# A change to a kernel

A Trainium2 kernel in raw Bass for eight cores. Each change is traced through the code before it is run; then its result is given, and at the end why.

## The inputs

From the reference program:

~~~python
kernel_name = 'mk_seq_postln_d1_jaxref_r8_8a362b'
~~~

The reference program's inputs, by name, type and shape, before any split over the cores:

~~~text
L0_attn_x: float32 [16, 512, 128]
L0_attn_Wq: float32 [128, 128]
L0_attn_bq: float32 [128]
L0_attn_Wk: float32 [128, 128]
L0_attn_bk: float32 [128]
L0_attn_Wv: float32 [128, 128]
L0_attn_bv: float32 [128]
L0_attn_Wo: float32 [128, 128]
L0_attn_bo: float32 [128]
L0_attn_Wks: float32 [128]
L0_attn_bks: float32 []
L0_ffn_gate_w: float32 [8, 128]
L0_ffn_w1: float32 [8, 128, 128]
L0_ffn_w2: float32 [8, 128, 128]
L0_ffn_w3: float32 [8, 128, 128]
L0_ffn_w1s: float32 [1, 128, 128]
L0_ffn_w2s: float32 [1, 128, 128]
L0_ffn_w3s: float32 [1, 128, 128]
~~~

## The kernel

This version passes the check below. Parts that the changes do not touch are left out, as marked.

~~~python
from contextlib import ExitStack
import numpy as np
import concourse.bass as bass
from concourse import mybir
ALU = mybir.AluOpType
ACT = mybir.ActivationFunctionType
F32 = mybir.dt.float32
BF16 = mybir.dt.bfloat16
F32R = mybir.dt.float32r
AX_X = mybir.AxisListType.X
CORES = 8
P = 128
BATCH, T, C = 16, 512, 128
SEQS = BATCH // CORES
HEADS = 16
HS = C // HEADS
KEEP = 64
QB = 64
NBLK = T // QB
NCAND = NBLK - 1
TURNS = SEQS * NBLK
EXPERTS = 8
NE = EXPERTS + 1
HIDDEN = 128
TILES = T // P
UNITS = 2
UT = SEQS * TILES // UNITS
UTOK = UT * P
SCALE = 1.0 / HS ** 0.5
EPS = 1e-5
MASKED = -1e30
KVS = 2 * C + 1
HALVES = 2
GRP = 4
SLOTS = HEADS // GRP
PER_BANK = HEADS // HALVES
PAIRS = PER_BANK // 2
VW = C + HS
VRING = 3
KRING = 3
SHARED = EXPERTS
ORDER = [SHARED] + list(range(EXPERTS))
N_UP = UNITS * NE
BIG = -MASKED
CONST_PARTS = [("ident", P), ("before", P), ("slot", KEEP), ("times", QB), ("head", SLOTS)]
BF16_PARTS = ["ident_bf", "negid_bf", "seen_bf", "future_bf", "minus_same_bf", "mask0"]
LATE_PARTS = [("lower8", EXPERTS * EXPERTS)]
def pairs_of_bf16(a):
    words = np.ascontiguousarray(a, np.float32).view(np.uint32)
    return ((words + 0x8000) >> 16).astype(np.uint16).view(np.float32)
# ... lines 51 to 70 left out
def post_ln_layer(nc, x, x_t, wq_t, bq, w_kvs, b_kvs, wo_t, bo, gate_t, w1, w3, w2, consts, out):
    gate_dram = nc.dram_tensor("gate_dram", (UNITS, EXPERTS, UTOK), F32, kind="Internal").ap()
    with ExitStack() as ctx:
        def sb(name, shape, dt=F32):
            return ctx.enter_context(nc.sbuf_tensor(name, shape, dt))
        def bank(name):
            return ctx.enter_context(nc.psum_tensor(name, [P, 512], F32))
        def sem(name):
            return ctx.enter_context(nc.semaphore(name))
# ... lines 80 to 127 left out
        perm = sb("perm", [P, KEEP])
        mask = sb("mask", [P, SEQS, NCAND, P], BF16)
        rowmax = sb("rowmax", [P, 2, HALVES, PAIRS])
        maxmask = sb("maxmask", [P, 2, HALVES, PAIRS, P], BF16)
# ... lines 132 to 179 left out
        y_out = sem("y_out")
        q_done, kv_done, tp_done, count_done = sem("q_done"), sem("kv_done"), sem("tp_done"), sem("count_done")
        a_done, b_done, o_done, y_done = sem("a_done"), sem("b_done"), sem("o_done"), sem("y_done")
        tiles_done = sem("tiles_done")
# ... lines 184 to 197 left out
        perm_ready, mask_ready, max_ready = sem("perm_ready"), sem("mask_ready"), sem("max_ready")
# ... lines 199 to 208 left out
        N_WEIGHTS = 4
        GROUP = P // GRP
        GROUP_ROWS = [slice(GROUP * g, GROUP * (g + 1)) for g in range(GRP)]
        FIRST = 2
        SPREAD = 16 * SLOTS
        ZEROING = 3
        W_PIECE = NE // 3
        W_PIECES = [(w, slice(e, e + W_PIECE)) for w in range(2) for e in range(0, NE, W_PIECE)]
        W_HI_AT, W_LO_AT = 7, 8
        BY_POOL = (6,)
        N_WARM = 8
        def wait(eng, s, count):
            if count > 0:
                eng.wait_ge(s, count)
        def turn_of(i):
            return i % SEQS, i // SEQS
        def cand_of(k):
            return max(k, 1)
        def nth(s, c):
            return SEQS * (c - 1) + s + 1
        def by_head_dim(ap):
            return ap.rearrange("p (g s d) -> p g d s", g=GRP, s=SLOTS)
        def in_rows(ap):
            return ap.rearrange("p (g d s) -> p g d s", g=GRP, s=SLOTS)
        def slot_rows(h):
            return slice(h, P, SLOTS)
        def nth_tile(s, t):
            return SEQS * t + s + 1
        def place(s, t):
            half = TILES // UNITS
            return t // half, half * s + t % half
        def y_bank(s, t):
            return bank_o if (s, t) == (SEQS - 1, TILES - 1) else bank_m
        def mask_of(s, k):
            return mask0 if k == 0 else mask[:, s, k - 1, :]
        def banks_of(n):
            return bank_a if n % 2 == 0 else bank_b
        def x_of(n):
            return x1t[:, n // NE, :] if n % NE == 0 else xe[:, n % 2, :]
        block = ctx.enter_context(nc.Block())
        @block.sync
        def _(sp):
            sp.dma_start(xt_sb[:, 0, :], x_t[0]).then_inc(xt_in[0], 16)
            sp.dma_start(table[:, 0:n_early], consts[:, 0:n_early]).then_inc(table_in, 16)
            sp.dma_start(xt_sb[:, 1, :], x_t[1]).then_inc(xt_in[1], 16)
            sp.wait_ge(qbd_zeroed, ZEROING)
            for s in range(SEQS):
                sp.wait_ge(q_bf_ready, s + 1)
                for h in range(SLOTS):
                    sp.dma_start(qbd_bf[slot_rows(h), s, FIRST:NBLK, h, :],
                                 q_bf[slot_rows(h), s, FIRST * QB:T].rearrange("p (k q) -> p k q", q=QB)
                                 ).then_inc(spread_bf_in[s], 16)
                sp.wait_ge(q_lo_done, s + 1)
                for h in range(SLOTS):
                    sp.dma_start(qbd_hl[slot_rows(h), s, FIRST:NBLK, :, h, :].rearrange("p k v q -> p (k v) q").bitcast(F32),
                                 q_hl[slot_rows(h), s, FIRST:NBLK].rearrange("p k v q -> p (k v) q").bitcast(F32)
                                 ).then_inc(spread_hl_in[s], 16)
            for s in range(SEQS):
                sp.dma_start(xn_sb[:, s], x[s].rearrange("(t p) c -> p t c", p=P)).then_inc(xn_in, 16)
            sp.dma_start(bo_sb[:], bo.to_broadcast([P, C])).then_inc(bo_in, 16)
            sp.dma_start(wo_sb[:], wo_t).then_inc(wo_in, 16)
            sp.dma_start(table[:, n_early:], consts[:, n_early:]).then_inc(late_in, 16)
            for dst, src in [(gate_w[:], gate_t), (w_in[:, 0], w1), (w_in[:, 1], w3), (w2_sb[:], w2)]:
                sp.dma_start(dst, src).then_inc(weights_in, 16)
            for u in range(UNITS):
                sp.wait_ge(gate_rows_ready, u + 1)
                sp.dma_start(gate_dram[u], gate_rows[:]).then_inc(gate_out, 16)
                sp.wait_ge(gate_out, 16 * u + 16)
                if u == 0:
                    sp.wait_ge(w_lo_ready, len(W_PIECES))
                for e in range(EXPERTS):
                    sp.dma_start(gate_b[u][:, e, :], gate_dram[u, e].partition_broadcast(P)).then_inc(gate_in[u][e], 16)
            half = TILES // UNITS
            for u in range(UNITS):
                sp.wait_ge(y_ready, u + 1)
                for s in range(SEQS):
                    sp.dma_start(out[s].rearrange("(t p) c -> p t c", p=P)[:, half * u:half * (u + 1), :],
                                 y_sb[:, u, half * s:half * (s + 1), :]).then_inc(y_out, 16)
            sp.wait_ge(y_out, 16 * UNITS * SEQS)
        @block.gpsimd
        def _(pool):
            pool.memset(minus_half[:], -0.5).then_inc(half_set, 1)
            pool.memset(eps[:], EPS).then_inc(half_set, 1)
            pool.memset(too_many[:], -(KEEP - 0.5) * BIG).then_inc(half_set, 1)
            pool.memset(vals[:], 0.0).then_inc(vals_zeroed, 1)
            pool.memset(qbd_hl[:, 0, FIRST:NBLK].bitcast(F32), 0.0).then_inc(qbd_zeroed, 1)
            pool.memset(qbd_hl[:, 1, FIRST:NBLK - 3].bitcast(F32), 0.0).then_inc(qbd_zeroed, 1)
            pool.wait_ge(half_set, 3)
            pool.wait_ge(vals_zeroed, 1)
            def spread_lo(s):
                shape = [P, FIRST, SLOTS, QB]
                pool.wait_ge(q_lo_done, s + 1)
                pool.tensor_tensor(
                    qbd_hl[:, s, 0:FIRST, 1], q_hl[:, s, 0:FIRST, 1].unsqueeze(2).to_broadcast(shape),
                    tables["head"].unsqueeze(1).unsqueeze(3).to_broadcast(shape), ALU.mult).then_inc(qlo_ready, 1)
            def chosen(s, c):
                pool.wait_ge(beats_ready, nth(s, c))
                wait(pool, kv_done, nth(s, c) - 1 if c > 1 else s)
                pool.tensor_scalar(perm[:], tables["slot"], wins[:], None, ALU.is_equal).then_inc(perm_ready, 1)
            def max_less_mask(i):
                s, k = turn_of(i)
                if k > 0:
                    pool.wait_ge(mask_ready, nth(s, k))
                for g in range(HALVES):
                    pool.wait_ge(max_ready, HALVES * i + g + 1)
                    wait(pool, b_done, HALVES * (i - 2) + g + 1 if i > 1 else 0)
                    pool.tensor_tensor(maxmask[:, i % 2, g], rowmax[:, i % 2, g].unsqueeze(2).to_broadcast([P, PAIRS, P]),
                                       mask_of(s, k).unsqueeze(1).to_broadcast([P, PAIRS, P]), ALU.add).then_inc(maxmask_ready, 1)
            def spread_values(s, c):
                pool.wait_ge(kvs_ready, nth(s, c))
                wait(pool, o_done, SEQS * (c - VRING) + s + 1 if c > VRING else 0)
                pool.tensor_copy(
                    vals[:, s, c % VRING].rearrange("p (j w) -> p j w", w=VW)[:, :, 0:C].rearrange(
                        "p j (g m) -> p j g m", g=GRP)[:, :, :, 0:HS],
                    kvs[:, s, c % 2, C:2 * C].rearrange("p (g j i) -> p j g i", g=GRP, j=GRP)).then_inc(vals_ready, 1)
            def inverse_deviation(u, sets, moments_ready, per_unit, added, ready):
                pool.wait_ge(moments_ready, per_unit * (u + 1))
                if sets == 0:
                    wait(pool, x1_ready, u)
                pool.tensor_tensor(var[:, sets], mv[:, sets, :, 1], eps[:], ALU.add).then_inc(added, 1)
                pool.wait_ge(added, u + 1)
                pool.tensor_tensor(rstd[:, sets], var[:, sets], minus_half[:], ALU.pow).then_inc(ready, 1)
            def scale_x(n):
                u, e = n // NE, n % NE
                if e == 0:
                    return
                pool.wait_ge(gate_in[u][ORDER[e]], 16)
                wait(pool, x_lo_ready[n % 2], n // 2)
                pool.tensor_tensor(x_of(n), x1t[:, u, :], gate_b[u][:, ORDER[e], :], ALU.mult).then_inc(xe_ready, 1)
            def lower_x(n):
                pool.wait_ge(x_hi_ready, n + 1)
                pool.tensor_tensor(x_lo[:, n % 2, :], x_of(n), x_hi[:, n % 2, :], ALU.subtract).then_inc(x_lo_ready[n % 2], 1)
            pool.wait_ge(table_in, 16)
            for i in range(TURNS + 2):
                s, k = turn_of(i)
                if i < TURNS and k + 1 < NCAND:
                    chosen(s, k + 1)
                if i in (0, 1):
                    spread_values(i, 1)
                    spread_lo(i)
                if 1 <= i and turn_of(i - 1)[1] + 2 <= NCAND:
                    spread_values(turn_of(i - 1)[0], turn_of(i - 1)[1] + 2)
                if i == 12:
                    inverse_deviation(0, 0, mv_ready, UT, var_done, rstd_ready)
                if i < TURNS:
                    max_less_mask(i)
                if i in (4, 5):
                    pool.wait_ge(bo_in, 16)
                    pool.wait_ge(xn_in, 16 * SEQS)
                    pool.tensor_tensor(xn_sb[:, i - 4], xn_sb[:, i - 4], bo_sb[:].unsqueeze(1).to_broadcast([P, TILES, C]),
                                       ALU.add).then_inc(res_ready, 1)
                if 0 <= i - W_LO_AT < len(W_PIECES):
# ... lines 361 to 373 left out
        def _(pe):
            def mm(out_, lhs, rhs, start=True, stop=True):
                return pe.matmul(out_, lhs, rhs, start=start, stop=stop, skip_group_check=True)
            m_read = [kt_lo_ready, 0]
            def use_bank_m(reader, count_after):
                wait(pe, *m_read)
                m_read[:] = reader, count_after
            def turn_rows():
                pe.wait_ge(one_set, 1)
                pe.wait_ge(rows_in, 32)
                mm(bank_b[1][:, 0:KVS], ones_row[:], rows_in_sb[:, C:C + KVS]).then_inc(bias_done, 1)
                pe.wait_ge(bq_row_ready, 1)
                mm(bank_b[0][:, 0:1], bq_row[:], ones_row[:, 0:1]).then_inc(bq_done, 1)
            def queries(s):
                pe.wait_ge(xt_in[s], 16)
                wait(pe, q_lo_done, s)
                mm(bank_o[:], wq_sb[:], xt_sb[:, s, :]).then_inc(q_done, 1)
            def project(s, c):
                if c == 1:
                    pe.wait_ge(xt_in[s], 16)
                    mm(bank_kv[s][:, 0:KVS], xt_sb[:, s, 0:P], wkvs_sb[:]).then_inc(kv_done, 1)
                    return
                pe.wait_ge(mask_ready, nth(s, c - 1))
                mm(bank_kv[s][KEEP:P, 0:KVS], xt_sb[:, s, QB * c:QB * (c + 1)], wkvs_sb[:])
                pe.wait_ge(perm_ready, nth(s, c - 1))
                mm(bank_kv[s][0:KEEP, 0:KVS], perm[:], kvs[:, s, (c - 1) % 2, :]).then_inc(kv_done, 1)
            def turn(s, c):
                pe.wait_ge(kvs_ready, nth(s, c))
                pe.transpose(bank_kv[s][:, 3 * P:4 * P], kvs[:, s, c % 2, 2 * C:KVS].to_broadcast([P, P]), ident)
                use_bank_m(kt_lo_ready, nth(s, c))
                pe.transpose(bank_m[:, 0:P], kvs[:, s, c % 2, 0:C], ident).then_inc(tp_done, 1)
            def count(s, c):
                pe.wait_ge(beats_ready, nth(s, c))
                mm(bank_kv[s][:, 3 * P:4 * P], seen_bf, beats[:], stop=False)
                mm(bank_kv[s][:, 3 * P:4 * P], ident_bf, future_bf, start=False).then_inc(count_done, 1)
            def ready_for_a(i):
                s, k = turn_of(i)
                if k < FIRST:
                    pe.wait_ge(qbf_ready, s + 1)
                else:
                    pe.wait_ge(spread_bf_in[s], SPREAD)
                pe.wait_ge(kt_ready, nth(s, cand_of(k)))
                if k > 0:
                    pe.wait_ge(mask_ready, nth(s, k))
                wait(pe, max_ready, HALVES * i)
            def ready_for_b(i):
                s, k = turn_of(i)
                if k < FIRST:
                    pe.wait_ge(qhi_ready, s + 1)
                    pe.wait_ge(qlo_ready, s + 1)
                else:
                    pe.wait_ge(spread_hl_in[s], SPREAD)
                pe.wait_ge(kt_lo_ready, nth(s, cand_of(k)))
                wait(pe, exp_done, HALVES * i)
            def step_a(i, g, n, first):
                s, k = turn_of(i)
                rows, half = GROUP_ROWS[g], g // 2
                if n == 0:
                    return mm(bank_a[half][:], minus_same_bf[rows, :], mask_of(s, k)[rows, :].unsqueeze(1).to_broadcast([GROUP, PAIRS, P]),
                              start=first, stop=False)
                p = n - 1
                at_ = P * (2 * (g % 2) + p)
                return mm(bank_a[half][:, at_:at_ + P], qbd_bf[rows, s, k, 2 * p:2 * p + 2, :].rearrange("p h q -> p (h q)"),
                          kt_bf[rows, s, cand_of(k) % KRING, :], start=False, stop=not first)
            def step_b(i, g, n, first):
                s, k = turn_of(i)
                rows, half = GROUP_ROWS[g], g // 2
                k_, v = ((kt_hi, 0), (kt_hi, 1), (kt_lo, 0))[n]
                return mm(bank_b[half][:, SLOTS * QB * (g % 2):SLOTS * QB * (g % 2 + 1)], k_[rows, s, cand_of(k) % KRING, :],
                          qbd_hl[rows, s, k, v].rearrange("p h q -> p (h q)"), start=first and n == 0, stop=False)
            def logits(a, b, between):
                if a is not None:
                    ready_for_a(a)
                if b is not None:
                    ready_for_b(b)
                for first, of_b, of_a in ((True, (0, 2), (1, 3)), (False, (1, 3), (0, 2))):
                    if not first:
                        between()
                    for n in range(3):
                        for g in of_b:
                            if b is not None:
                                last = step_b(b, g, n, first)
                                if n == 2 and first:
                                    last.then_inc(tiles_done, 1)
                        for g in of_a:
                            if a is not None:
                                last = step_a(a, g, n, first)
                                if n == 2 and not first:
                                    last.then_inc(a_done, 1)
                                if n == 2 and first:
                                    last.then_inc(tiles_done, 1)
            def subtract_maxima(i):
                for g in range(HALVES):
                    pe.wait_ge(maxmask_ready, HALVES * i + g + 1)
                    for p in range(PAIRS):
                        last = mm(bank_b[g][:, p * P:(p + 1) * P],
                                  maxmask[:, i % 2, g, p], negid_bf,
                                  start=False, stop=p == PAIRS - 1)
                    last.then_inc(b_done, 1)
            def values(i):
                s, k = turn_of(i)
                c = cand_of(k)
                wait(pe, attn_ready, i)
                if i == 0:
                    pe.wait_ge(q_lo_done, SEQS)
                pe.wait_ge(vals_ready, nth(s, c))
                pe.wait_ge(exp_done, HALVES * i + 2)
                if k == 0:
                    pe.wait_ge(weighted, s + 1)
                for col in range(2):
                    for j in range(GRP):
                        for g in range(GRP):
                            rows = slice(32 * g, 32 * g + 32)
                            lhs = ones_head[:, j, :] if col else vals[:, s, c % VRING, C * j + 32 * g:C * j + 32 * g + 32]
                            last = mm(bank_o[rows, QB * col:QB * (col + 1)], lhs, probs[:, i % 2, GRP * g + j, :],
                                      start=col == 0 and j == 0, stop=j == GRP - 1)
                last.then_inc(o_done, 1)
            def project_out(s, t):
                n = nth_tile(s, t)
                pe.wait_ge(attn_ready, SEQS * (2 * t + 1) + s + 1)
                if n == 1:
                    pe.wait_ge(wo_in, 16)
                if n < SEQS * TILES:
                    use_bank_m(z1_ready, n)
                mm(y_bank(s, t)[:, 0:C], attn[:, s].rearrange("p k q -> p (k q)"), wo_sb[:]).then_inc(y_done, 1)
            def turn_x1(u):
                pe.wait_ge(x1_ready, u + 1)
                use_bank_m(x1t_ready, u + 1)
                for t in range(UT):
                    last = pe.transpose(bank_m[:, t * P:(t + 1) * P], x1[:, u, t, :], ident)
                last.then_inc(x1t_done, 1)
            def gate_logits(u):
                use_bank_m(lsub_ready, u + 1)
                for t in range(UT):
                    last = mm(bank_m[:, EXPERTS * t:EXPERTS * (t + 1)], x1t[:, u, t * P:(t + 1) * P], gate_w[:])
                last.then_inc(logit_done, 1)
            def turn_gates(u):
                pe.wait_ge(gate_ready, u + 1)
                use_bank_m(gate_rows_ready, u + 1)
                for t in range(UT):
                    last = pe.transpose(bank_m[0:EXPERTS, t * P:(t + 1) * P], gate[:, t, :], ident)
                last.then_inc(gatet_done, 1)
            def up(n):
                e = ORDER[n % NE]
                if n == 0:
                    pe.wait_ge(max_ready, HALVES * TURNS)
                    pe.wait_ge(w_lo_ready, len(W_PIECES))
                elif n == 1:
                    pe.wait_ge(exp_done, HALVES * TURNS)
                else:
                    pe.wait_ge(hid_ready, n - 1)
                pe.wait_ge(x_lo_ready[n % 2], n // 2 + 1)
                hi, lo = x_hi[:, n % 2, :], x_lo[:, n % 2, :]
                for w, (bank_, done) in enumerate(zip(banks_of(n), (g_done, u_done))):
                    mm(bank_[:], w_hi[:, w, e, :], hi, stop=False)
                    mm(bank_[:], w_hi[:, w, e, :], lo, start=False, stop=False)
                    mm(bank_[:], w_lo[:, w, e, :], hi, start=False).then_inc(done, 1)
            def down(n):
                u, e = n // NE, n % NE
                pe.wait_ge(hid_ready, n + 1)
                if e == 0:
                    pe.wait_ge(mask_ready, nth(SEQS - 1, NCAND))
                    pe.wait_ge(kt_lo_ready, nth(SEQS - 1, NCAND))
                for t in range(UT):
                    last = mm(bank_kv[u][:, t * C:(t + 1) * C], hid[:, n % 2, t * P:(t + 1) * P], w2_sb[:, ORDER[e], :],
                              start=e == 0 and t == 0, stop=e == NE - 1)
                if e == NE - 1:
                    last.then_inc(ffn_done, 1)
            pe.wait_ge(still_zeroed, 1)
            for _ in range(N_WARM):
                mm(bank_a[0][:], still[:, 0:P], still[:])
            turn_rows()
            pe.wait_ge(wkvs_in, 16)
            pe.wait_ge(wkvs_ready, 1)
            project(0, 1)
            pe.wait_ge(wq_ready, 1)
            queries(0)
            pe.wait_ge(table_in, 16)
            turn(0, 1)
            for i in range(TURNS + 2):
                s, k = turn_of(i)
                s1, k1 = turn_of(i - 1)
                if 1 <= i and k1 + 2 <= NCAND:
                    turn(s1, k1 + 2)
                if i <= TURNS:
                    def between():
                        if k < NCAND:
                            count(s, k + 1)
                        pe.wait_ge(tiles_done, HALVES + 2 * HALVES * i if i < TURNS else 2 * HALVES * TURNS)
                    logits(i if i < TURNS else None, i - 1 if i else None, between)
                if i == 0:
                    project(1, 1)
                    queries(1)
                    turn(1, 1)
                if i == 13:
                    gate_logits(0)
                if 1 <= i <= TURNS:
                    subtract_maxima(i - 1)
                if i >= 4 and turn_of(i - 4)[1] % 2 == 1:
                    project_out(turn_of(i - 4)[0], turn_of(i - 4)[1] // 2)
                if i == 14:
                    turn_gates(0)
                if i < TURNS and k + 2 <= NCAND:
                    project(s, k + 2)
                if i == TURNS:
                    up(0)
                if i >= 2:
                    values(i - 2)
                if i == 12:
                    turn_x1(0)
            project_out(0, TILES - 1)
            project_out(1, TILES - 1)
            up(1)
            for n in range(N_UP):
                if 2 <= n + 1 < N_UP:
                    up(n + 1)
                down(n)
                if n == 1:
                    turn_x1(1)
                if n == 2:
                    gate_logits(1)
                if n == 5:
                    turn_gates(1)
        @block.scalar
        def _(act):
            act.dma_start(rows_in_sb[:, 0:C], bq.rearrange("c o -> o c")).then_inc(rows_in, 16)
            act.dma_start(rows_in_sb[:, C:C + KVS], b_kvs).then_inc(rows_in, 16)
            act.dma_start(wk_in_sb[:], w_kvs[:, 0:C]).then_inc(wk_in, 16)
            act.dma_start(wkvs_sb[:, C:KVS], w_kvs[:, C:KVS]).then_inc(wkvs_in, 16)
            act.dma_start(wq_in_sb[:], wq_t).then_inc(wq_in, 16)
            act.wait_ge(half_set, 3)
            act.activation(warm[:], eps[:], ACT.Exp)
            act.wait_ge(wk_in, 16)
            act.activation(in_rows(wkvs_sb[:, 0:C]), by_head_dim(wk_in_sb[:]), ACT.Copy).then_inc(wkvs_ready, 1)
            act.wait_ge(wq_in, 16)
            act.activation(in_rows(wq_sb[:]), by_head_dim(wq_in_sb[:]), ACT.Copy).then_inc(wq_ready, 1)
            def rough_queries(s):
                act.wait_ge(q_done, s + 1)
                act.wait_ge(bq_ready, 1)
                act.activation(q_bf[:, s], bank_o[:], ACT.Identity, bias=bq_sb[:]).then_inc(q_bf_ready, 1)
            def queries(s):
                act.activation(q_hl[:, s, :, 0, :], bank_o[:].rearrange("p (k q) -> p k q", q=QB), ACT.Identity,
                               bias=bq_sb[:]).then_inc(q_ready, 1)
            def keys(s, c):
                act.wait_ge(tp_done, nth(s, c))
                if c > KRING:
                    act.wait_ge(b_done, HALVES * (SEQS * (c - KRING) + s + 1))
                act.activation(kt_hi[:, s, c % KRING, :], bank_m[:, 0:P], ACT.Copy).then_inc(kt_hi_ready, 1)
                act.activation(kt_bf[:, s, c % KRING, :], bank_m[:, 0:P], ACT.Copy).then_inc(kt_ready, 1)
            def masks(s, c):
                act.wait_ge(count_done, nth(s, c))
                act.activation(mask[:, s, c - 1, :], bank_kv[s][:, 3 * P:4 * P], ACT.Relu, bias=too_many[:],
                               scale=BIG).then_inc(mask_ready, 1)
            def exps(i, g):
                act.wait_ge(b_done, HALVES * i + g + 1)
                act.activation(probs[:, i % 2, PER_BANK * g:PER_BANK * (g + 1)].rearrange("p h q -> p (h q)"),
                               bank_b[g][:], ACT.Exp, scale=SCALE).then_inc(exp_done, 1)
            def norm1(u):
                act.wait_ge(shift_ready, u + 1)
                act.wait_ge(rstd_ready, u + 1)
                for t in range(UT):
                    last = act.activation(x1[:, u, t, :], z1[:, u, t, :], ACT.Identity, bias=shift[:, t:t + 1],
                                          scale=rstd[:, 0, t:t + 1])
                last.then_inc(x1_ready, 1)
            def copy_x1t(u):
                act.wait_ge(x1t_done, u + 1)
                act.wait_ge(kv_done, nth(SEQS - 1, NCAND))
                act.activation(x1t[:, u], bank_m[:], ACT.Copy).then_inc(x1t_ready, 1)
            def exp_gates(u):
                act.wait_ge(lsub_ready, u + 1)
                act.activation(lexp[:], lsub[:], ACT.Exp).then_inc(lexp_ready, 1)
            def copy_gates(u):
                act.wait_ge(gatet_done, u + 1)
                wait(act, gate_out, 16 * u)
                act.activation(gate_rows[:], bank_m[0:EXPERTS, :], ACT.Copy).then_inc(gate_rows_ready, 1)
            def upper_x(n):
                if n < 2:
                    act.wait_ge(qhi_ready, SEQS)
                    act.wait_ge(qlo_ready, SEQS)
                    act.wait_ge(spread_hl_in[n], SPREAD)
                    act.wait_ge(b_done, HALVES * SEQS * FIRST)
                wait(act, u_done, n - 1)
                if n % NE:
                    act.wait_ge(xe_ready, n - n // NE)
                else:
                    act.wait_ge(x1t_ready, n // NE + 1)
                act.activation(x_hi[:, n % 2, :], x_of(n), ACT.Copy).then_inc(x_hi_ready, 1)
            def silu(n):
                act.wait_ge(g_done, n + 1)
                if n < 2:
                    act.wait_ge(o_done, TURNS - 1)
                wait(act, hid_ready, n - 1)
                act.activation(silu_g[:, n % 2], banks_of(n)[0][:], ACT.Silu).then_inc(silu_done, 1)
            rough_queries(0)
            keys(0, 1)
            queries(0)
            for i in range(TURNS + 1):
                if 1 <= i and turn_of(i - 1)[1] + 2 <= NCAND:
                    keys(turn_of(i - 1)[0], turn_of(i - 1)[1] + 2)
                if i == 13:
                    copy_x1t(0)
                if i < TURNS and turn_of(i)[1] < NCAND:
                    masks(turn_of(i)[0], turn_of(i)[1] + 1)
                if i == 0:
                    rough_queries(1)
                    keys(1, 1)
                    queries(1)
                for g in range(HALVES):
                    if i >= 1:
                        exps(i - 1, g)
                if i == 12:
                    norm1(0)
                if i == 13:
                    exp_gates(0)
                if i == 14:
                    copy_gates(0)
                if 0 <= i - W_HI_AT < len(W_PIECES):
                    w, of = W_PIECES[i - W_HI_AT]
                    act.wait_ge(weights_in, 16 * N_WEIGHTS)
                    act.activation(w_hi[:, w, of, :], w_in[:, w, of, :], ACT.Copy).then_inc(w_hi_ready, 1)
                if i == 13:
                    upper_x(0)
            upper_x(1)
            for n in range(N_UP):
                silu(n)
                if n < N_UP - 2:
                    upper_x(n + 2)
                if n == 1:
                    norm1(1)
                if n == 2:
                    copy_x1t(1)
                if n == 3:
                    exp_gates(1)
                if n == 5:
                    copy_gates(1)
        @block.vector
        def _(dve):
            dve.memset(still[:], 0.0).then_inc(still_zeroed, 1)
            dve.memset(ones_head[:], 0.0).then_inc(ones_zeroed, 1)
            dve.memset(ones_row[:], 1.0).then_inc(one_set, 1)
            dve.memset(bias_new[0:KEEP, :], 0.0).then_inc(bias_new_zeroed, 1)
            dve.memset(qbd_bf[:, :, FIRST:NBLK].rearrange("p s k h q -> p s (k h q)").bitcast(F32), 0.0)
            dve.wait_ge(rows_in, 32)
            dve.tensor_copy(in_rows(bq_row[:]), by_head_dim(rows_in_sb[:, 0:C])).then_inc(bq_row_ready, 1)
            dve.memset(qbd_hl[:, 1, NBLK - 3:NBLK].bitcast(F32), 0.0).then_inc(qbd_zeroed, 1)
            dve.wait_ge(bias_done, 1)
            dve.tensor_copy(in_rows(bias_all[:, 0:C]), by_head_dim(bank_b[1][:, 0:C])).then_inc(bias_ready, 1)
            dve.tensor_copy(bias_all[:, C:KVS], bank_b[1][:, C:KVS]).then_inc(bias_ready, 1)
            dve.wait_ge(bq_done, 1)
            dve.tensor_copy(bq_sb[:], bank_b[0][:, 0:1]).then_inc(bq_ready, 1)
            dve.wait_ge(ones_zeroed, 1)
            for j in range(GRP):
                dve.memset(ones_head[:, j, HS * j:HS * (j + 1)], 1.0)
            def spread(from_, to, done):
                shape = [P, FIRST, SLOTS, QB]
                dve.tensor_tensor(to, from_.unsqueeze(2).to_broadcast(shape),
                                  tables["head"].unsqueeze(1).unsqueeze(3).to_broadcast(shape), ALU.mult).then_inc(done, 1)
            def spread_bf(s):
                dve.wait_ge(q_bf_ready, s + 1)
                spread(q_bf[:, s, 0:FIRST * QB].rearrange("p (k q) -> p k q", q=QB), qbd_bf[:, s, 0:FIRST], qbf_ready)
            def spread_hi(s):
                spread(q_hl[:, s, 0:FIRST, 0], qbd_hl[:, s, 0:FIRST, 0], qhi_ready)
            def split_q(s):
                dve.wait_ge(q_ready, s + 1)
                dve.scalar_tensor_tensor(q_hl[:, s, :, 1, :], bank_o[:].rearrange("p (k q) -> p k q", q=QB), bq_sb[:],
                                         q_hl[:, s, :, 0, :], ALU.add, ALU.subtract).then_inc(q_lo_done, 1)
            def split_keys(s, c):
                dve.wait_ge(kt_hi_ready, nth(s, c))
                dve.wait_ge(kt_ready, nth(s, c))
                dve.tensor_tensor(kt_lo[:, s, c % KRING, :], bank_m[:, 0:P], kt_hi[:, s, c % KRING, :],
                                  ALU.subtract).then_inc(kt_lo_ready, 1)
            def candidates(s, c):
                dve.wait_ge(kv_done, nth(s, c))
                if c > 2:
                    dve.wait_ge(vals_ready, nth(s, c - 2))
                bias = bias_all if c == 1 else bias_new
                if c == 2 and s == 0:
                    dve.wait_ge(bias_new_ready, 1)
                dve.tensor_tensor(kvs[:, s, c % 2, :], bank_kv[s][:, 0:KVS], bias[:], ALU.add).then_inc(kvs_ready, 1)
            def ranks(s, c):
                dve.wait_ge(tp_done, nth(s, c))
                own = kvs[:, s, c % 2, 2 * C:KVS]
                others = bank_kv[s][:, 3 * P:4 * P]
                dve.scalar_tensor_tensor(ties[:], others, own, tables["before"], ALU.is_equal, ALU.mult).then_inc(ties_done, 1)
                dve.wait_ge(ties_done, nth(s, c))
                wait(dve, count_done, nth(s, c) - 1)
                wait(dve, perm_ready, min(nth(s, c) - 1, SEQS * (NCAND - 1)))
                dve.scalar_tensor_tensor(beats[:], others, own, ties[:], ALU.is_lt, ALU.add,
                                         accum_out=wins[:]).then_inc(beats_ready, 1)
            def maxima(i):
                wait(dve, maxmask_ready, HALVES * (i - 1))
                for g in range(HALVES):
                    dve.wait_ge(a_done, HALVES * i + g + 1)
                    dve.tensor_reduce(rowmax[:, i % 2, g], bank_a[g][:].rearrange("p (a j) -> p a j", a=PAIRS),
                                      AX_X, ALU.max).then_inc(max_ready, 1)
            def normalise(i):
                s, k = turn_of(i)
                dve.wait_ge(o_done, i + 1)
                dve.reciprocal(rden[:], bank_o[:, QB:2 * QB]).then_inc(rden_done, 1)
                dve.wait_ge(rden_done, i + 1)
                if k >= 2 and k % 2 == 0:
                    dve.wait_ge(y_done, nth_tile(s, k // 2 - 1))
                dve.tensor_tensor(attn[:, s, k % 2, :], bank_o[:, 0:QB], rden[:], ALU.mult).then_inc(attn_ready, 1)
            def residual(s, t):
                u, j = place(s, t)
                n = nth_tile(s, t)
                dve.wait_ge(y_done, n)
                if t == 0:
                    dve.wait_ge(res_ready, s + 1)
                dve.tensor_tensor(z1[:, u, j, :], y_bank(s, t)[:, 0:C], xn_sb[:, s, t, :], ALU.add).then_inc(z1_ready, 1)
            def tile_moments(s, t):
                u, j = place(s, t)
                n = nth_tile(s, t)
                dve.wait_ge(z1_ready, n)
                if s == 0 and t == TILES // UNITS:
                    dve.wait_ge(shift_ready, 1)
                dve.bn_stats(stats[:, 0, j, :], z1[:, u, j, :]).then_inc(stats_done, 1)
                dve.wait_ge(stats_done, n)
                dve.bn_aggr(mv[:, 0, j, :], stats[:, 0, j, :]).then_inc(mv_ready, 1)
            def shift1(u):
                dve.wait_ge(rstd_ready, u + 1)
                wait(dve, x1_ready, u)
                dve.scalar_tensor_tensor(shift[:], mv[:, 0, :, 0], -1.0, rstd[:, 0], ALU.mult, ALU.mult).then_inc(shift_ready, 1)
            def norm2_moments(u):
                dve.wait_ge(ffn_done, u + 1)
                dve.tensor_tensor(z2[:, u], bank_kv[u][:].rearrange("p (t c) -> p t c", c=C), x1[:, u], ALU.add).then_inc(z2_ready, 1)
                dve.wait_ge(z2_ready, u + 1)
                for t in range(UT):
                    dve.bn_stats(stats[:, 1, t, :], z2[:, u, t, :]).then_inc(stats2_done, 1)
                dve.wait_ge(stats2_done, UT * (u + 1))
                for t in range(UT):
                    last = dve.bn_aggr(mv[:, 1, t, :], stats[:, 1, t, :])
                last.then_inc(mv2_ready, 1)
            def norm2(u):
                dve.wait_ge(rstd2_ready, u + 1)
                for t in range(UT):
                    last = dve.tensor_scalar(y_sb[:, u, t, :], z2[:, u, t, :], mv[:, 1, t, 0:1], rstd[:, 1, t:t + 1],
                                             ALU.subtract, ALU.mult)
                last.then_inc(y_ready, 1)
            over_e = [P, UT, EXPERTS]
            over_ee = [P, UT, EXPERTS, EXPERTS]
            GATE_STEPS = 9
            def gates_shift(u):
                logits = bank_m[:, 0:UT * EXPERTS].rearrange("p (t e) -> p t e", e=EXPERTS)
                dve.wait_ge(logit_done, u + 1)
                dve.wait_ge(late_in, 16)
                dve.tensor_reduce(lmax[:], logits, AX_X, ALU.max).then_inc(gate_step, 1)
                dve.wait_ge(gate_step, GATE_STEPS * u + 1)
                dve.tensor_tensor(lsub[:], logits, lmax[:].unsqueeze(2).to_broadcast(over_e),
                                  ALU.subtract).then_inc(lsub_ready, 1)
            def gate_chain(u, ins, at_):
                ins.then_inc(gate_step, 1)
                dve.wait_ge(gate_step, GATE_STEPS * u + at_)
            def pairs_of_scores():
                return score[:].unsqueeze(2).to_broadcast(over_ee), score[:].unsqueeze(3).to_broadcast(over_ee)
            def gates_softmax(u):
                dve.wait_ge(lexp_ready, u + 1)
                gate_chain(u, dve.tensor_reduce(lsum[:], lexp[:], AX_X, ALU.add), 2)
                gate_chain(u, dve.reciprocal(linv[:], lsum[:]), 3)
                gate_chain(u, dve.tensor_tensor(score[:], lexp[:], linv[:].unsqueeze(2).to_broadcast(over_e), ALU.mult), 4)
                other, own = pairs_of_scores()
                gate_chain(u, dve.tensor_tensor(equal[:], other, own, ALU.is_equal), 5)
                ee = equal[:].rearrange("p t e f -> p t (e f)")
                gate_chain(u, dve.tensor_tensor(ee, ee, tables["lower8"].unsqueeze(1).to_broadcast(
                    [P, UT, EXPERTS ** 2]), ALU.mult), 6)
            def gates_choose(u):
                other, own = pairs_of_scores()
                gate_chain(u, dve.tensor_tensor(better[:], other, own, ALU.is_gt), 7)
                gate_chain(u, dve.tensor_tensor(better[:], better[:], equal[:], ALU.add), 8)
                gate_chain(u, dve.tensor_reduce(rank8[:], better[:], AX_X, ALU.add), 9)
                dve.scalar_tensor_tensor(gate[:], rank8[:], 1.5, score[:], ALU.is_lt, ALU.mult).then_inc(gate_ready, 1)
            def lower_x(n):
                dve.wait_ge(x_hi_ready, n + 1)
                dve.tensor_tensor(x_lo[:, n % 2, :], x_of(n), x_hi[:, n % 2, :], ALU.subtract).then_inc(x_lo_ready[n % 2], 1)
            def hidden(n):
                dve.wait_ge(silu_done, n + 1)
                dve.wait_ge(u_done, n + 1)
                dve.tensor_tensor(hid[:, n % 2, :], silu_g[:, n % 2], banks_of(n)[1][:], ALU.mult).then_inc(hid_ready, 1)
            def weigh(i):
                dve.wait_ge(exp_done, HALVES * i + 2)
                e = probs[0:QB, i % 2]
                dve.tensor_tensor(e, e, tables["times"][0:QB, :].unsqueeze(1).to_broadcast([QB, HEADS, QB]),
                                  ALU.mult).then_inc(weighted, 1)
            dve.wait_ge(bias_ready, 2)
            dve.wait_ge(bias_new_zeroed, 1)
            dve.tensor_copy(bias_new[KEEP:P, :], bias_all[KEEP:P, :]).then_inc(bias_new_ready, 1)
            candidates(0, 1)
            dve.wait_ge(table_in, 16)
            spread_bf(0)
            ranks(0, 1)
            dve.wait_ge(bq_ready, 1)
            split_q(0)
            for i in range(TURNS + 2):
                s, k = turn_of(i)
                if 0 < i < TURNS and k < NCAND:
                    ranks(s, k + 1)
                if 1 <= i and turn_of(i - 1)[1] + 2 <= NCAND:
                    split_keys(turn_of(i - 1)[0], turn_of(i - 1)[1] + 2)
                if i >= 3:
                    normalise(i - 3)
                if i == 13:
                    gates_shift(0)
                if i == 14:
                    gates_choose(0)
                if i == 12:
                    shift1(0)
                if i < TURNS:
                    maxima(i)
                if i == 0:
                    split_keys(0, 1)
                    spread_hi(0)
                    candidates(1, 1)
                    spread_bf(1)
                    split_q(1)
                    split_keys(1, 1)
                    spread_hi(1)
                if i in (1, 2):
                    weigh(i - 1)
                if i < TURNS and k + 2 <= NCAND:
                    candidates(s, k + 2)
                if i >= 4 and turn_of(i - 4)[1] % 2 == 1:
                    residual(turn_of(i - 4)[0], turn_of(i - 4)[1] // 2)
                    tile_moments(turn_of(i - 4)[0], turn_of(i - 4)[1] // 2)
                if i == 13:
                    gates_softmax(0)
                if i == 15:
                    lower_x(0)
            lower_x(1)
            normalise(TURNS - 1)
            residual(0, TILES - 1)
            residual(1, TILES - 1)
            for n in range(N_UP):
                if n == 1:
                    shift1(1)
                hidden(n)
                if n == 0:
                    tile_moments(0, TILES - 1)
                    tile_moments(1, TILES - 1)
                if n < N_UP - 2 and n + 2 not in BY_POOL:
                    lower_x(n + 2)
                if n == 3:
                    gates_shift(1)
                if n == 4:
                    gates_softmax(1)
                    gates_choose(1)
                if n == NE:
                    norm2_moments(0)
                if n == NE + 4:
                    norm2(0)
            norm2_moments(1)
            norm2(1)
def kernel(**inputs):
    import concourse.bacc as bacc
    from concourse.bass_utils import run_bass_kernel_spmd
    a = {k.replace("L0_", ""): np.asarray(v) for k, v in inputs.items()}
    experts = {n: np.concatenate([a[f"ffn_{n}"], a[f"ffn_{n}s"]]) for n in ("w1", "w3", "w2")}
    split = {"x": a["attn_x"], "x_t": a["attn_x"].transpose(0, 2, 1)}
    repeated = {
        "wq_t": a["attn_Wq"].T,
        "bq": a["attn_bq"][:, None],
        "w_kvs": np.concatenate([a["attn_Wk"].T, a["attn_Wv"].T, a["attn_Wks"][:, None]], axis=1),
        "b_kvs": np.concatenate([a["attn_bk"], a["attn_bv"], a["attn_bks"].reshape(1)])[None, :],
        "wo_t": a["attn_Wo"].T,
        "bo": a["attn_bo"][None, :],
        "gate_t": a["ffn_gate_w"].T,
        "w1": experts["w1"].transpose(1, 0, 2),
        "w3": experts["w3"].transpose(1, 0, 2),
        "w2": experts["w2"].transpose(1, 0, 2),
        "consts": shape_constants(),
    }
    repeated = {n: np.ascontiguousarray(v) for n, v in repeated.items()}
    maps = []
    for core in range(CORES):
        own = {n: np.ascontiguousarray(v[core * SEQS:(core + 1) * SEQS]) for n, v in split.items()}
        maps.append({f"in_{n}": v for n, v in {**own, **repeated}.items()})
    nc = bacc.Bacc("TRN2", target_bir_lowering=False, num_devices=CORES)
    args = [nc.dram_tensor(n, v.shape, mybir.dt.from_np(v.dtype), kind="ExternalInput").ap() for n, v in maps[0].items()]
    args.append(nc.dram_tensor("out_y", (SEQS, T, C), F32, kind="ExternalOutput").ap())
# ... lines 952 to 955 left out
~~~

## The check

Each version is built for the chip and then run in the instruction-level simulator with its race detector on. The run must end, and the outputs must be finite and agree with the reference within bounds. A version can fail by a data race, a semaphore race, a deadlock, NaN or inf, wrong values, a read of memory that it has not written, or a refusal by the build. The simulator fills memory that was never written with NaN and refuses most reads of bytes that still belong to an earlier tile. The race detector takes semaphore waits and drains, with what follows from them, as order. Queue order serves between TensorE's matmuls and transposes, except in the row-tile case below; on another engine it does not order a compute instruction's write after an earlier compute instruction's read, whatever the distance. It also counts as data races, when nothing orders them, two engines on one PSUM bank and 32-partition quadrant, reads included; two matmuls from different row tiles of one tiling mode into one bank and quadrant; and two Pool instructions in which different Q7 cores both read or both write the same 16 partitions, the cores being counted from each operand's start partition. A wait on an engine's compute instruction covers its earlier compute instructions. Most reads of SBUF or PSUM bytes last written under another tensor's name are refused, padding included.

## Change 1, to the kernel above

~~~diff
--- before.py
+++ after.py
@@ -553,7 +553,7 @@
             for i in range(TURNS + 2):
                 s, k = turn_of(i)
                 s1, k1 = turn_of(i - 1)
-                if 1 <= i and k1 + 2 <= NCAND:
+                if 2 <= i and k1 + 2 <= NCAND:
                     turn(s1, k1 + 2)
                 if i <= TURNS:
                     def between():
@@ -561,6 +561,8 @@
                             count(s, k + 1)
                         pe.wait_ge(tiles_done, HALVES + 2 * HALVES * i if i < TURNS else 2 * HALVES * TURNS)
                     logits(i if i < TURNS else None, i - 1 if i else None, between)
+                if i == 1:
+                    turn(0, 2)
                 if i == 0:
                     project(1, 1)
                     queries(1)
@@ -668,12 +670,14 @@
             keys(0, 1)
             queries(0)
             for i in range(TURNS + 1):
-                if 1 <= i and turn_of(i - 1)[1] + 2 <= NCAND:
+                if 2 <= i and turn_of(i - 1)[1] + 2 <= NCAND:
                     keys(turn_of(i - 1)[0], turn_of(i - 1)[1] + 2)
                 if i == 13:
                     copy_x1t(0)
                 if i < TURNS and turn_of(i)[1] < NCAND:
                     masks(turn_of(i)[0], turn_of(i)[1] + 1)
+                if i == 1:
+                    keys(0, 2)
                 if i == 0:
                     rough_queries(1)
                     keys(1, 1)
@@ -865,9 +869,9 @@
             split_q(0)
             for i in range(TURNS + 2):
                 s, k = turn_of(i)
-                if 0 < i < TURNS and k < NCAND:
+                if 1 < i < TURNS and k < NCAND:
                     ranks(s, k + 1)
-                if 1 <= i and turn_of(i - 1)[1] + 2 <= NCAND:
+                if 2 <= i and turn_of(i - 1)[1] + 2 <= NCAND:
                     split_keys(turn_of(i - 1)[0], turn_of(i - 1)[1] + 2)
                 if i >= 3:
                     normalise(i - 3)
@@ -884,13 +888,17 @@
                     spread_hi(0)
                     candidates(1, 1)
                     spread_bf(1)
-                    split_q(1)
+                    ranks(1, 1)
                     split_keys(1, 1)
-                    spread_hi(1)
+                if i == 1:
+                    split_keys(0, 2)
                 if i in (1, 2):
                     weigh(i - 1)
                 if i < TURNS and k + 2 <= NCAND:
                     candidates(s, k + 2)
+                if i == 0:
+                    split_q(1)
+                    spread_hi(1)
                 if i >= 4 and turn_of(i - 4)[1] % 2 == 1:
                     residual(turn_of(i - 4)[0], turn_of(i - 4)[1] // 2)
                     tile_moments(turn_of(i - 4)[0], turn_of(i - 4)[1] // 2)
~~~

### Trace

**Step 1. The diff, hunk by hunk.**
- PE, `if 2 <= i and k1 + 2 <= NCAND`: the i=1 call `turn(0, 2)` leaves the head of the trip. It writes `bank_kv[0][:, 384:512]` and `bank_m[:, 0:128]`, waits `kvs_ready`, and increments `tp_done`.
- PE, `if i == 1: turn(0, 2)`: the same call comes back after `logits(1, 0, between)`.
- ACT: `keys(0, 2)` moves behind `masks(1, 1)` at i=1. It touches `bank_m`, `kt_hi`, `kt_bf`, `kt_hi_ready`, `kt_ready`.
- DVE, `if 1 < i < TURNS` and `2 <= i`: `ranks(1, 1)` and `split_keys(0, 2)` leave the head of trip i=1.
- DVE, trip i=0: `ranks(1, 1)` goes in after `spread_bf(1)`; `split_q(1)` and `spread_hi(1)` move behind `candidates(0, 2)`. It writes `ties`, `beats`, `wins`, `q_hl` and `qbd_hl`, and raises `ties_done`, `beats_ready`, `q_lo_done` and `qhi_ready`.
- DVE, trip i=1: `split_keys(0, 2)` follows `maxima(1)`.

**Step 2. Numbering.** `nth(s, c) = 2(c-1)+s+1`, so (0,1)=1, (1,1)=2, (0,2)=3, (1,2)=4, (0,3)=5. PE's projections run (0,1), (1,1), (0,2), (1,2), which makes `kv_done` 1, 2, 3, 4. The turns now run (0,1) before the loop, (1,1) in trip 0, (0,2) in trip 1 after the logits, and (1,2) at the head of trip 2. `tp_done` therefore still counts 1, 2, 3, 4. The ranks run (0,1), (1,1), (0,2) at i=2, and (1,2) at i=3. The order of `beats_ready` and `ties_done` is unchanged. From i=2 on, the conditions are the old ones, so a middle trip such as i=7 and the last trips are untouched.

**Step 3. Does the new PE trip 1 hang?** `logits(1, 0)` waits in `ready_for_a(1)` for `qbf_ready` 2, `kt_ready` 2 and `max_ready` 2, and in `ready_for_b(0)` for `qhi_ready` 1, `qlo_ready` 1 and `kt_lo_ready` 1. Then `between` runs `count(1, 1)`, needing `beats_ready` 2, which DVE now gives in trip 0. The group (0,2) keys are not needed here: `cand_of(0)` is 1. `turn(0, 2)` next waits `kvs_ready` 3, from `candidates(0, 2)` in DVE trip 0, and `kt_lo_ready` 2 through `use_bank_m`, from `split_keys(1, 1)`. Both come before DVE's wait on PE trip 1 in `maxima(1)`. No cycle appears there.

**Step 4. Does DVE trip 0 hang?** `candidates(1, 1)` needs `kv_done` 2, and `ranks(1, 1)` needs `tp_done` 2, from PE's `project(1, 1)` and `turn(1, 1)`, issued after `logits(0)`. It also needs `count_done` 1 and `perm_ready` 1; Pool's `chosen(0, 1)` is first in its loop and needs only `beats_ready` 1. `split_keys(1, 1)` needs ACT's `keys(1, 1)`, after `masks(0, 1)` and `rough_queries(1)`. `candidates(0, 2)` needs `kv_done` 3: `project(0, 2)` waits `mask_ready` 1 and `perm_ready` 1, both available. `split_q(1)` then needs `q_ready` 2. PE's `values(0)`, with `q_lo_done` 2, is in trip 2. ACT in trip 1 meets `masks(1, 1)` on `count_done` 2 and `keys(0, 2)` on `tp_done` 3, in the order PE produces them. This closes with no deadlock.

**Step 5. PSUM banks.** Does `turn(0, 2)` write `bank_kv[0]` beside a reader? `masks(0, 1)` read it, and `project(0, 2)` waited `mask_ready` 1; `candidates(0, 2)` read it, and `kvs_ready` 3 is waited. Does `ranks(1, 1)` read `bank_kv[1]` beside a PE write? Its next writer is `count(1, 1)`, behind `beats_ready` 2. `project(0, 2)`, which may run at that time, is in `bank_kv[0]`. `bank_o` for `split_q(1)`: ACT's two reads precede `q_ready` 2, and the next PE write is `values(0)`, behind `q_lo_done` 2. `bank_m` in `turn(0, 2)` waits for `split_keys(1, 1)`, which itself waited `kt_ready` 2. The banks hold.

**Step 6. Single buffers of the ranking.** `ties`, `beats`, `wins` and `perm` have one copy each. `ranks(1, 1)` overwrites `beats` after `count_done` 1, which is `count(0, 1)`, and `wins` after `perm_ready` 1, which is Pool's read in `chosen(0, 1)`. `ties` was last read by the scalar_tensor_tensor of `ranks(0, 1)`, and its completion reaches DVE through `beats_ready` 1 → `count_done` 1. But the write of `ties` comes before that wait inside `ranks`. Is it covered earlier? `split_keys(0, 1)` does not cover it, but `maxima(0)` waits `a_done` 2, and PE's final A matmuls come after `between`, where `count(0, 1)` waited `beats_ready` 1. Covered.

**Step 7. `perm`.** Who reads and who rewrites it? The reader is `mm(bank_kv[s][0:KEEP, 0:KVS], perm[:], kvs[...]).then_inc(kv_done, 1)`. The permutation of (0,1) is read in `project(0, 2)`, which raises `kv_done` to 3. The next writer is Pool's `chosen(1, 1)` at i=1, with the waits
`pool.wait_ge(beats_ready, nth(s, c))` = 2 and
`wait(pool, kv_done, nth(s, c) - 1 if c > 1 else s)` = 1.
The explicit count 1 covers only `project(0, 1)`. The read needs 3. So the order has to come through `beats_ready` 2.

Before the change, `ranks(1, 1)` stood at the head of DVE trip 1, behind `candidates(0, 2)` with its `dve.wait_ge(kv_done, nth(s, c))` = 3. `beats_ready` 2 thus carried `kv_done` 3 with it.

After the change, `ranks(1, 1)` is before `candidates(0, 2)` in trip 0. What DVE has waited for in trip 0 by then: `a_done` 2, `kt_hi_ready` 1, `kt_ready` 1, `kv_done` 2, `q_bf_ready` 2, `tp_done` 2, `ties_done` 2, `count_done` 1, `perm_ready` 1. The furthest PE instruction among these is `turn(1, 1)`, issued before `project(0, 2)`.

**Step 8. Does Pool have another path?** Before `chosen(1, 1)`, Pool has waited `half_set` 3, `vals_zeroed` 1, `table_in`, `beats_ready` 1, `kvs_ready` 1, `q_lo_done` 1, and `max_ready` 1 and 2. The last reach PE through `a_done` 2, inside `logits(0)`, earlier than `project(0, 2)`. No path reaches `kv_done` 3. The write of `perm` by Pool and its read by PE are therefore unordered. The architecture page of the Trainium skill states that engines run in parallel and synchronize only through semaphores, so nothing else orders these accesses. If Pool ran ahead, PE would also select with sequence 1's permutation.

**Step 9. Do later turns share this?** `chosen(0, 2)` waits `kv_done` 2 while the previous permutation is read at 4. There `ranks(0, 2)`, at i=2, still follows `candidates(1, 2)` in DVE trip 1, which waits `kv_done` 4. Only the pair `project(0, 2)` / `chosen(1, 1)` is open.

**Step 10. Weighing.** Operands and shapes are unchanged, the build has nothing new to refuse, and no unwritten bytes are read: `kvs` of (1,1) is written by `candidates(1, 1)`, and `wait(tp_done, 2)` follows its `kvs_ready`. Left-out lines (allocations, the Pool tail, `shape_constants`) do not bear on the waits of `chosen(1, 1)`. The forecast is a data race on `perm` in SBUF, between Pool's `tensor_scalar` for (1,1) and PE's matmul in `project(0, 2)`, present in the dependency graph whatever the timing.

Verdict before the run: it fails with a data race (chance of passing: 4 in 100).

### Result

The version failed with a data race.

~~~text
RaceCondition: Single-core race (core 0)
WRITE(perm) without proper synchronization with prior op READ(perm) which is PE instruction #34, but this WRITE is only synchronized with PE instructions through #32.
Prior Instruction I-448 :  PE Matmult wait:S[perm_ready]>=1 out=[dt.float32@bank_kv0_set:[[512, 64], [1, 257]]] in=[dt.float32@kvs_set+257:[[1028, 128], [1, 257]], dt.float32@perm_set:[[64, 128], [1, 64]]] start_tensor_calc=True stop_tensor_calc=True tile_size=(128, 64) tile_position=(0, 0)  update:S[kv_done]++1
Current Instruction I-138 :  PL TensorScalarPtr wait:S[kv_done]>=1 out=[dt.float32@perm_set:[[64, 128], [1, 64]]] in=[dt.float32@table_set+256:[[836, 128], [1, 64]], dt.float32@wins_set:[[1, 128], [1, 1]]] op0=AluOpType.is_equal reverse0=False op1=AluOpType.bypass reverse1=False apply_transpose=False is_tensor_scalar_addr=False is_scalar_tensor_tensor=False is_tensor_tensor_scan=False negate_second_output=False  update:S[perm_ready]++1
~~~

## Trying a fix

Step 7 found this fault: PE instruction #34 is the read of perm in project(0, 2), which raises kv_done to 3, while Pool's write in chosen(1, 1) waits only for S[kv_done]>=1. The early ranks(1, 1) removed the cover, so chosen needs its own count.

~~~diff
--- before.py
+++ after.py
@@ -304,5 +304,5 @@
             def chosen(s, c):
                 pool.wait_ge(beats_ready, nth(s, c))
-                wait(pool, kv_done, nth(s, c) - 1 if c > 1 else s)
+                wait(pool, kv_done, nth(s, c) + 1 if nth(s, c) > 1 else 0)
                 pool.tensor_scalar(perm[:], tables["slot"], wins[:], None, ALU.is_equal).then_inc(perm_ready, 1)
             def max_less_mask(i):
~~~

The permutation before number n is read by the projection that raises kv_done to n + 1, so chosen(1, 1) now waits for 3 and chosen(0, 2) for 4. That projection stands in PE trip n - 2 and needs only perm_ready n - 1, so no cycle forms. The next increment needs perm_ready n, after the wait. The remaining risk is a fault in the moved ranks or keys that this race hid; the printed waits appear to cover them. Chance of passing: 92 in 100.

The patched version passed the check.

The run confirms that the raised count closes the race and that no second fault shows in the simulator; the patched version was not run on a chip. It cures the fault and keeps the reordering: `chosen(1, 1)` merely gives up running before `project(0, 2)` has read `perm`. "waits only for S[kv_done]>=1" omits `beats_ready` 2, and "needs only perm_ready n - 1" omits `mask_ready` n - 1. No other printed place needs mending.

## Why change 1 failed

The deciding rule, from the check's text, is that order between engines comes from semaphore waits and drains, with what follows from them. In the passing kernel `candidates(0, 2)` protected the single `perm`: it waited for the projection, and `ranks(1, 1)`, later on DVE, passed that order to Pool.

A chip is exposed too: the Trainium skill's architecture page says engines synchronize only through semaphores, so Pool could overwrite `perm` before PE reads it. Neither version was run on a chip, so wrong numbers there were not observed.

The trace in hindsight. The forecast was right. Steps 7 and 8 decided it, and both hold: the first found the lost order, the second closed Pool's other paths.

Step 9 recounts correctly: `chosen(0, 2)` waits 2 for a read at 4, and `candidates(1, 2)` still supplies 4. The patched version raises the explicit count for every call of `chosen` after the first, so its pass does not test that step alone. Since it keeps the reordering, its pass does bear out, for the simulator, what steps 3 to 6 concluded about deadlock, `bank_m`, `bank_kv` and `ties`. Step 8 assumed that the left-out Pool lines add no wait in trip 0 that reaches `project(0, 2)`; the message's "through #32" bears that out.

To carry over. When a producer is moved earlier on its engine, list the waits it no longer follows and check each consumer that got its order for reusing a single buffer through that producer's semaphore. Compare the consumer's explicit count with the count raised by the buffer's last reader; where it is lower, some other wait or an explicit drain must still carry that reader's completion.
